# A change to a kernel

A Trainium2 kernel in raw Bass. Each change is traced through the code before it is run; then its result is given, and at the end why.

## The inputs

From the reference program:

~~~python
kernel_name = 'mk_decoder_postln_d1_seqx_r4_7557f7'
~~~

The reference program's inputs, by name, type and shape:

~~~text
x: float32 [16, 128, 1024]
ctx_4096: float32 [16, 128, 1024]
L0_attn_w_q: float32 [1024, 1024]
L0_attn_w_k: float32 [1024, 1024]
L0_attn_w_v: float32 [1024, 1024]
L0_attn_w_out: float32 [1024, 1024]
L0_xattn_weight: float32 [128, 128, 3]
L0_ffn_w_gate: float32 [2752, 1024]
L0_ffn_w_up: float32 [2752, 1024]
L0_ffn_w_down: float32 [1024, 2752]
~~~

## The kernel

This version passes the check below. Parts that the changes do not touch are left out, as marked.

~~~python
from contextlib import ExitStack
import numpy as np
import concourse.bass as bass
from concourse import mybir
P = 128
B, S, D = 16, 128, 1024
H, HD = 16, 64
KT = D // P
I = 2752
IT = -(-I // P)
HALF = 512
WCH = 16
# ... lines 13 to 38 left out
class Steps:
    def __init__(self, eng, sem):
        self.eng, self.sem, self.start, self.turn, self.n = eng, sem, 0, 0, 0
    def done(self, ins):
        ins.then_inc(self.sem, 1)
        self.n += 1
        return self.n
    def wait(self, n):
        self.eng.wait_ge(self.sem, self.start + self.turn + n)
    def loop(self, turn, per):
        self.start, self.turn, self.n, self.per = self.start + self.n, turn * per, 0, per
# ... lines 50 to 52 left out
        self.start, self.turn, self.n = self.start + turns * self.per, 0, 0
DVE_TURN = {"sum": 19, "cut": 25}
POOL_TURN = {"sum": 5, "cut": 5}
DVE_TURN2 = 19
def decoder(nc, x, xT_in, ctx, wqT, wkT, wvT, woT, w_ffn, conv_w, cos, sin, causal, ident, out):
# ... lines 58 to 60 left out
    with ExitStack() as stack:
# ... lines 62 to 65 left out
        ps = stack.enter_context(nc.psum_tensor("ps", [P, 8, HALF], F32))
# ... lines 67 to 71 left out
        weights = sb("weights", [P, 4 * KT + 2, D], F32)
        w_parts = weights[:, 0:4 * KT].rearrange("p j n -> p (j n)").bitcast(F16) \
            .rearrange("p (m k a n) -> p m k a n", m=4, k=KT, a=2)
        xres = weights[:, 4 * KT]
        oT = weights[:, 4 * KT + 1].bitcast(F16).rearrange("p (a t n) -> p a t n", a=2, t=KT)
# ... lines 77 to 111 left out
        undo_out = sb("undo_out", [P, 1], F32)
        undo = sb("undo", [P, 3, 2], F32)
# ... lines 114 to 118 left out
        qkT = sb("qkT", [P, 2, 4, P], F32)
# ... lines 120 to 170 left out
        w_high = sem("w_high")
        w_split = sem("w_split")
# ... lines 173 to 179 left out
        xres_loaded = sem("xres_loaded")
# ... lines 181 to 191 left out
        pj_full = [sem("pj_full0"), sem("pj_full1")]
        pj_free = [sem("pj_free0"), sem("pj_free1")]
        roped = sem("roped")
        scores_full = sem("scores_full")
# ... lines 196 to 201 left out
        oT_ready = sem("oT_ready")
# ... lines 203 to 244 left out
        out_stored = sem("out_stored")
        def wch_uses(b, mode, c):
            return b * (SUMS // 2) + c // 2 if mode == "sum" else b * (CUTS // 2) + (PASS * (SUMS - CUTS) // 2 + c // 2)
# ... lines 248 to 256 stand in the diff
        squares = idle_tern.bitcast(BF16)[:, 0:D]
        ones = idle_tern.bitcast(F32)[:, D // 2:D // 2 + P]
        def raw_wait(eng, n):
            m, t = (n - 2) // KT, (n - 2) % KT
            if n >= 2 and m < 3:
                if t == KT - 1 and m == 0:
                    eng.wait_ge(q1_full, 2)
                elif t == KT - 1:
                    eng.wait_ge(pj_full[1], m + 1)
                else:
                    eng.wait_ge(raw_used, (KT - 1) * m + t + 1)
        PJ, TR, SC, OB = 0, 2, 4, 6
        NORM = 4
        TH, AC = 4, 6
        def turns(eng, body, steps=None, per=None, alone=1):
            for mode, lo, hi in (("sum", 0, PASS), ("cut", PASS, B - 2)):
                body(lo, mode, True, True)
                if mode == "sum" and alone > 1:
                    for b in range(1, alone):
                        body(b, mode, True, True)
                    lo = alone - 1
# ... lines 278 to 283 left out
            body(B - 2, "plain", True, False)
            body(B - 1, "plain", False, False)
        block = stack.enter_context(nc.Block())
        @block.sync
        def _(sp):
# ... lines 289 to 306 left out
            sp.dma_start(sim_dram[:, 0, 0:1], zrow[0:B], allow_slow_non_contiguous=True).then_inc(sims_stored, 16)
# ... lines 308 to 316 left out
            def store_x1(n, src):
                sp.wait_ge(x1_ready, n + 1)
                sp.dma_start(x1_dram[bass.ds(n, 1)].rearrange("o s d -> s (o d)"), src).then_inc(x1_stored, 16)
            def turn(b, mode, has_next, has_next2):
# ... lines 321 to 331 left out
                second = isinstance(b, int) and b == 1
                if mode != "plain" and not second:
                    w_load(0)
                    w_load(1)
                if has_next2:
                    sp.wait_ge(parts_ready, b + 2)
                    if isinstance(b, int) and b == 0:
# ... lines 339 to 342 left out
                row = ctx[bass.ds(b, 1)].rearrange("o (p j) c -> p (o j) c", j=8)
                sp.dma_start(ctx9[:, 0:8], row).then_inc(ctx_loaded, 16)
                sp.dma_start(ctx9[0:P - 1, 8:9], row[1:P, 0:1]).then_inc(ctx_loaded, 16)
# ... lines 346 to 351 stand in the diff
                    sp.dma_start(xres, x[bass.ds(b, 1)].rearrange("o s d -> s (o d)")).then_inc(xres_loaded, 16)
                else:
                    for w in range(2):
                        sp.wait_ge(pj_full[w], pj_uses(B - 1, 5) + 1)
# ... lines 356 to 365 left out
                if has_next and not has_next2:
# ... lines 367 to 370 left out
                    sp.wait_ge(parts_ready, B)
# ... lines 372 to 383 left out
                if not has_next:
                    sp.wait_ge(pair_free[0], 1)
                    load_x1(1)
                    store_x1(b - 1, xres)
                sp.wait_ge(sims_ready, b + 1)
                for j, row in ((0, 1), (1, 2), (1, 0)):
                    off = 1 if row == 0 else 0
                    dst = sim_dram[bass.ds(b, 1), row, off:off + D].rearrange("o (p t) -> p (o t)", t=8)
# ... lines 392 to 398 stand in the diff
            sp.wait_ge(sims_stored, 16 * (3 * B + 1))
            def turn2(i, load):
                if load:
# ... lines 402 to 405 left out
                if isinstance(i, int) and i == B - 1:
                    for c in range(2):
                        half = slice(c * HALF, (c + 1) * HALF)
                        sp.wait_ge(out_ready, B + c)
# ... lines 410 to 414 left out
            with sp.Fori(1, B - 2) as i:
                turn2(i, True)
            turn2(B - 2, False)
            turn2(B - 1, False)
            sp.wait_ge(out_stored, 16 * (B + 1))
        @block.tensor
        def _(pe):
# ... lines 422 to 427 left out
            def product(bank, partsT, weights, half, split=None, tiles=range(KT)):
                for t in tiles:
                    if split is not None:
                        pe.wait_ge(w_split, split + t + 1)
                    for a, w in ((0, 0), (0, 1), (1, 0)):
                        ins = nc.tensor.matmul(ps[:, bank], partsT[:, a, t], weights[:, t, w, half * HALF:(half + 1) * HALF],
                                               start=(t == 0 and a + w == 0), stop=(t == KT - 1 and a == 1))
                return ins
            def qkv(n, j, part=None):
# ... lines 437 to 444 left out
                if part != 1:
                    pe.wait_ge(pj_free[j % 2], pj_uses(n, j))
                tiles = range(KT) if part is None else range(part * KT // 2, (part + 1) * KT // 2)
                ins = product(PJ + j % 2, xT, w_parts[:, m], half, tiles=tiles)
                if part != 0:
                    ins.then_inc(pj_full[j % 2], 1)
# ... lines 451 to 460 left out
            def xq_T(n, uses):
                pe.wait_ge(xq_ready, n + 1)
                if not (isinstance(uses, int) and uses == 0):
                    pe.wait_ge(pair_free[1], uses)
                bank = ps[:, 2].bitcast(BF16)
                for t in range(KT):
                    ins = nc.tensor.transpose(bank[:, t * P:(t + 1) * P], xq[:, t * P:(t + 1) * P], idb[:])
                ins.then_inc(pair_full[1], 1)
            def w_total(m):
                pe.wait_ge(w_squared, KT * (m + 1))
                if m >= 2:
                    pe.wait_ge(w_norm_sum, m - 1)
                nc.tensor.matmul(ps[:, NORM + m % 2, 0:KT], ones, wsq[:, m], start=True, stop=True).then_inc(w_norm, 1)
            def first_qkv(m):
                at = (PJ, TR, PJ)[m]
                if m == 2:
                    for half in range(2):
                        pe.wait_ge(pj_free[half], 1)
                for h in range(KT // 2):
# ... lines 480 to 483 left out
                    for xb, bank in ((v, at), (x_in, OB)) if m == 0 else ((v, at),):
                        if bank == OB and h == 0:
                            pe.wait_ge(x_loaded, 16)
# ... lines 487 to 492 stand in the diff
                                                       start=(t == 0), stop=(t == KT - 1))
                                if t == KT - 1 and bank == OB:
                                    ins.then_inc(q1_full, 1)
                                elif t == KT - 1:
# ... lines 497 to 504 stand in the diff
                def proj(j, part=None):
                    if has_next:
                        qkv(b + 1, j, part)
                def qk_T(u):
                    pe.wait_ge(roped, 4 if isinstance(b, int) and b == 0 else b * 4 + (2 * u + 2))
                    transposes(tr_pair(b, u), [s[:, (4 * u + t) * P:(4 * u + t + 1) * P] for s in (q, k) for t in range(4)])
                def scores(u):
                    for w in range(2):
                        pe.wait_ge(tr_free[w], tr_pair(b, u) + 1)
                    pe.wait_ge(scores_free, b * 4 + 2 * u)
                    if isinstance(b, int) and b == 0:
                        pe.wait_ge(w_norm_sum, 4)
                    for t in range(4):
                        for r in range(2):
                            ins = nc.tensor.matmul(ps[:, SC + r, t * P:(t + 1) * P], qkT[64 * r:64 * r + 64, 0, t],
                                                   qkT[64 * r:64 * r + 64, 1, t], start=True, stop=True)
                    ins.then_inc(scores_full, 1)
                def prob_T(u):
                    pe.wait_ge(prob_ready, b * 4 + (2 * u + 2))
                    transposes(tr_pair(b, 2 + u), [prob[:, r, t] for r in range(2) for t in range(4)])
                def pv(u):
                    for w in range(2):
                        pe.wait_ge(tr_free[w], tr_pair(b, 2 + u) + 1)
                    for c in range(2):
                        pe.wait_ge(pj_free[c], pj_uses(b, 4 + c) + 1)
                    pe.wait_ge(oT_ready, b * 2)
                    if isinstance(b, int) and b == 0:
                        pe.wait_ge(q1_free, u + 1)
                    if isinstance(b, int) and b == PASS and u == 0:
# ... lines 534 to 540 left out
                def out_proj(n, c, bank, split=None):
                    pe.wait_ge(oT_ready, n * 2 + 2)
                    product(bank + c, oT, w_parts[:, 3], c, split).then_inc(pj_full[c], 1)
                if not has_next:
                    qk_T(0)
                    pe.wait_ge(convw_ready, 1)
                    for c in range(2):
                        pe.wait_ge(pj_free[c], pj_out(b - 1))
                    conv(0, 0)
                    scores(0)
                    qk_T(1)
                    out_proj(b - 1, 0, OB)
                    scores(1)
                    prob_T(0)
                    out_proj(b - 1, 1, OB)
                    pe.wait_ge(pj_free[0], pj_out(b - 1) + 1)
                    pv(0)
                    prob_T(1)
                    pe.wait_ge(pj_free[1], pj_out(b - 1) + 1)
                    pv(1)
                    out_proj(b, 0, OB)
                    xq_T(0, 0)
                    out_proj(b, 1, OB)
                    return
                if isinstance(b, int) and b == 0:
                    qk_T(0)
                    proj(1)
                    scores(0)
                    qk_T(1)
                    proj(3)
                    scores(1)
# ... lines 572 to 590 stand in the diff
                    pe.wait_ge(oT_ready, b * 2)
                    nc.tensor.matmul(ps[:, OB, 0:3], ones, abs_sum[:, 0:3], start=True, stop=True).then_inc(abs_summed, 1)
                scores(0)
                qk_T(1)
                proj(1)
                scores(1)
                prob_T(0)
                proj(2)
                pv(0)
                proj(3)
                prob_T(1)
                proj(4)
                pv(1)
                proj(5)
# ... lines 605 to 611 stand in the diff
            for m in range(3):
                first_qkv(m)
            w_total(3)
            pe.wait_ge(const_in, 64)
            turns(pe, turn, alone=2)
            def turn2(i, has_next):
                pe.wait_ge(pair_free[1], i * 4 + 1)
                for c, (at, n) in enumerate(CHUNKS):
# ... lines 620 to 622 left out
                    for a, w8m in enumerate((gate8, up8)):
                        for t in range(KT):
                            ins = nc.tensor.matmul(ps[:, 2 * w + a, 0:n], xqT[:, t], w8m[:, t, at:at + n],
                                                   start=(t == 0), stop=(t == KT - 1))
                        ins.then_inc((gate_full, pair_full)[a][w], 1)
                if has_next:
                    conv(i + 1, i * 4 + 4)
                if isinstance(i, int) and i == 0:
                    pe.wait_ge(padded, 2)
                    for c in range(2):
                        pe.wait_ge(pj_free[c], pj_out(B - 1) + 1)
                for u, (lo, hi) in enumerate(HT_USES):
                    w = u % 2
                    if not (isinstance(i, int) and i == 0 and u < 2):
                        pe.wait_ge(trh_free[w], i * 2 + u // 2)
                    pe.wait_ge(hq_ready, i * 4 + HQ_NEEDS[u])
                    bank = ps[:, TH + w].bitcast(BF16)
                    for t in range(lo, hi):
                        ins = nc.tensor.transpose(bank[:, (t - lo) * P:(t - lo + 1) * P], hq[:, t * P:(t + 1) * P], idb[:])
                    ins.then_inc(trh_full[w], 1)
                if not (isinstance(i, int) and i == 0):
# ... lines 644 to 674 left out
        def _(act):
            def copy_bank(w, pair, dst):
                act.wait_ge(tr_full[w], pair + 1)
                nc.scalar.copy(dst, ps[:, TR + w].rearrange("p (t n) -> p t n", t=4)).then_inc(tr_free[w], 1)
            def high_x(n):
                act.wait_ge(x_scale, n + 1)
                act.wait_ge(pj_full[1], pj_uses(n - 1, 5) + 1)
                nc.scalar.mul(xT[:, 0].rearrange("p t n -> p (t n)"), x_in[:], xfit[:, 4:5]).then_inc(parts_high, 1)
            def v_chunk(n, c):
                act.wait_ge(pj_full[c], pj_uses(n, 4 + c) + 1)
                if isinstance(n, int) and n == 0:
                    act.wait_ge(w_scale, 3)
                    nc.scalar.mul(v[:, c * HALF:(c + 1) * HALF], ps[:, PJ + c], scale0[:, 2:3]) \
                        .then_inc(pj_free[c], 3 if c == 0 else 1)
                else:
                    act.wait_ge(pv_full, n * 2)
                    nc.scalar.mul(v[:, c * HALF:(c + 1) * HALF], ps[:, PJ + c], FOLD).then_inc(pj_free[c], 1)
# ... lines 692 to 695 left out
            def high_w(n):
                m, t = n // KT, n % KT
                act.wait_ge(w_scale, m + 1)
                raw_wait(act, n)
                if n >= 2:
                    act.wait_ge(w_split, n - 1)
                nc.scalar.mul(w_parts[:, m, t, 0], raw_w(n), wnorm[:, m, 2:3]).then_inc(w_high, 1)
# ... lines 703 to 707 left out
            def turn(b, mode, has_next, has_next2):
                first = isinstance(b, int) and b == 0
                def abs_chunk(c):
                    if mode == "sum":
                        act.wait_ge(wch_loaded[c % 2], b * (16 * SUMS // 2) + 16 * (c // 2 + 1))
                        nc.scalar.activation(wch[:, c % 2], wch[:, c % 2], ACT.Abs,
                                             accum_out=abs_part[:, bass.ds(b * SUMS + c, 1)]).then_inc(wch_free[c % 2], 1)
                def sign_chunk(c):
                    if mode == "cut":
                        n = (b - PASS) * CUTS + c
                        act.wait_ge(thr_table, 1)
                        if not (isinstance(n, int) and n == 0):
# ... lines 720 to 728 left out
                def exps(u):
                    for r in range(2):
                        act.wait_ge(max_ready, b * 4 + (2 * u + r + 1))
                        for t in range(4):
                            h = 8 * u + 2 * t + r
                            ins = nc.scalar.activation(prob[:, r, t], prob[:, r, t], ACT.Exp, scale=undo[:, 0, 0:1],
                                                       bias=negmax[:, r, t:t + 1], accum_out=rowsum[:, h:h + 1])
                        ins.then_inc(exp_ready, 1)
                def oT_high_part(u):
                    if u == 0:
                        act.wait_ge(pj_full[1], b * 4 + 3)
                    act.wait_ge(pv_full, b * 2 + (u + 1))
                    nc.scalar.copy(oT[:, 0, 4 * u:4 * u + 4], ps[:, OB + u].rearrange("p (t n) -> p t n", n=P)) \
                        .then_inc(oT_high, 1)
                def ctx_square():
                    act.wait_ge(ctx_loaded, b * 32 + 32)
                    act.wait_ge(dots_ready, b)
                    nc.scalar.square(sq[:], ctx9[:]).then_inc(ctx_squared, 1)
# ... lines 747 to 797 stand in the diff
                    abs_chunk(0)
                sign_chunk(0)
# ... lines 800 to 809 stand in the diff
                abs_chunk(2)
                abs_chunk(3)
                act.wait_ge(pv_full, b * 2 + 1)
                for w in range(2):
                    copy_bank(w, tr_pair(b, 3), probT[:, w])
                abs_chunk(4)
                abs_chunk(5)
                sign_chunk(2)
                prelude = has_next and not has_next2
                if prelude:
# ... lines 820 to 822 left out
                if not has_next:
                    round_x(0)
                    ctx_square()
                if has_next:
                    v_chunk(b + 1, 0)
                if prelude:
                    conv_high_part(0, 2)
                sign_chunk(3)
                if has_next2:
                    high_x(b + 2)
                if has_next:
                    v_chunk(b + 1, 1)
                sign_chunk(4)
                sign_chunk(5)
                abs_chunk(6)
                abs_chunk(7)
            def square(n):
                m, t = n // KT, n % KT
                act.wait_ge(w_in[m][t // 2] if n else w0_first, 16)
                if n:
                    act.wait_ge(w_squared, n)
                nc.scalar.activation(squares, raw_w(n), ACT.Square,
                                     accum_out=wsq[:, m, t:t + 1]).then_inc(w_squared, 1)
            for n in range(3 * KT):
                square(n)
            high_w(KT)
            for t in range(1, 6):
                high_w(KT + t)
                square(3 * KT + t - 1)
# ... lines 852 to 862 stand in the diff
            def turn2(i, has_next):
                for c, (at, n) in enumerate(CHUNKS):
                    w = c % 2
# ... lines 866 to 868 left out
                    if has_next and 1 <= c <= 3:
# ... lines 870 to 874 left out
                if has_next:
                    round_x(i + 1)
            turn2(0, True)
            with act.Fori(1, B - 1) as i:
                turn2(i, True)
            turn2(B - 1, False)
        @block.vector
        def _(dve):
# ... lines 883 to 885 left out
            def rope(n, j, at=None):
                raw = isinstance(n, int) and n == 1 and j in (0, 2)
                if raw:
                    dve.wait_ge(q1_full, j // 2 + 1)
                else:
                    dve.wait_ge(pj_full[j % 2], pj_uses(n, j) + 1)
                dve.wait_ge(roped, n * 4 + (j if at is None else at))
                src = ps[:, OB + j // 2 if raw else PJ + j % 2]
# ... lines 894 to 903 left out
                ins.then_inc(q1_free if raw else pj_free[j % 2], 1)
                if isinstance(n, int) and n == 1:
                    if raw:
                        dve.wait_ge(q1_free, j // 2 + 1)
                    else:
                        dve.wait_ge(pj_free[j % 2], pj_uses(n, j) + 1)
                    dve.wait_ge(tr_full[j % 2], tr_pair(0, j // 2) + 1)
# ... lines 911 to 913 left out
            def x_maximum(n):
                first = isinstance(n, int) and n == 0
                if first:
                    dve.wait_ge(x0_first, 16)
                    dve.wait_ge(x0_loaded, 16)
                else:
                    dve.wait_ge(x_loaded, n * 16)
                    dve.wait_ge(x_max_all, n)
                nc.vector.tensor_reduce(xfit[:, 0:1], v[:] if first else x_in[:], AX_X, ALU.max,
                                        apply_absolute_value=True).then_inc(x_max, 1)
            def x_factors(n):
                dve.wait_ge(x_max_all, n + 1)
                s = st.done(nc.vector.tensor_scalar(xfit[:, 1:2], xfit[:, 6:7], 1e-30, None, ALU.max))
                st.wait(s)
                s = st.done(power(xfit[:, 2:3], xfit[:, 1:2]))
                st.wait(s)
                s = st.done(nc.vector.reciprocal(xfit[:, 3:4], xfit[:, 2:3]))
                st.wait(s)
                nc.vector.tensor_scalar(xfit[:, 4:5], xfit[:, 3:4], FIT, None, ALU.mult).then_inc(x_scale, 1)
                s = st.done(nc.vector.tensor_scalar(xfit[:, 5:6], xfit[:, 2:3], 1.0 / FIT / FOLD, None, ALU.mult))
                st.wait(s)
            def x_undo(slot):
                st.done(nc.vector.scalar_tensor_tensor(out=undo[:, slot, 0:1], in0=xfit[:, 5:6], scalar=xfit[:, 5:6],
                                                       in1=wboth[:, 0:1], op0=ALU.mult, op1=ALU.mult))
                s = st.done(nc.vector.tensor_scalar(undo[:, slot, 1:2], xfit[:, 5:6], wboth[:, 1:2], None, ALU.mult))
                st.wait(s)
            def low_x(n):
                dve.wait_ge(parts_high, n + 1)
                high, low = (xT[:, a].rearrange("p t n -> p (t n)") for a in range(2))
                nc.vector.scalar_tensor_tensor(out=low, in0=x_in[:], scalar=xfit[:, 4:5], in1=high, op0=ALU.mult,
                                               op1=ALU.subtract).then_inc(parts_ready, 2 if isinstance(n, int) and n == 1 else 1)
# ... lines 945 to 1013 left out
            def split_w(m, tiles):
# ... lines 1015 to 1026 left out
            def turn(b, mode, has_next, has_next2):
# ... lines 1028 to 1039 left out
                def mask_max(u):
                    dve.wait_ge(scores_full, b * 2 + (u + 1))
                    dve.wait_ge(tr_full[1], b * 4 if u == 0 else tr_pair(b, 2) + 1)
                    for r in range(2):
                        n = b * 4 + (2 * u + r + 1)
                        nc.vector.tensor_tensor(prob[:, r], ps[:, SC + r].rearrange("p (t n) -> p t n", t=4),
                                                maskb[:].unsqueeze(1).broadcast_to([P, 4, P]), ALU.min).then_inc(scores_free, 1)
                        dve.wait_ge(scores_free, n)
                        s = st.done(nc.vector.tensor_reduce(negmax[:, r], prob[:, r], AX_X, ALU.max))
                        st.wait(s)
                        nc.vector.tensor_scalar(negmax[:, r], negmax[:, r], undo[:, 0, 0:1], -1.0, ALU.mult, ALU.mult) \
                            .then_inc(max_ready, 1)
                def normalise(u):
                    for r in range(2):
                        dve.wait_ge(exp_ready, b * 4 + (2 * u + r + 1))
                        sums = slice(8 * u + r, 8 * u + 8, 2)
                        st.wait(st.done(nc.vector.reciprocal(rinv[:, sums], rowsum[:, sums])))
                        nc.vector.tensor_tensor(prob[:, r], prob[:, r], rinv[:, sums].unsqueeze(2).broadcast_to([P, 4, P]),
                                                ALU.mult).then_inc(prob_ready, 1)
                def oT_low_part(u):
# ... lines 1060 to 1070 stand in the diff
                    dve.wait_ge(pj_full[c], pj_out(n) + 1)
                    half = res[:, c * HALF:(c + 1) * HALF]
                    nc.vector.scalar_tensor_tensor(out=half, in0=ps[:, bank + c], scalar=scalar, in1=half,
                                                   op0=ALU.mult, op1=ALU.add).then_inc(pj_free[c], 1)
                    dve.wait_ge(pj_free[c], pj_out(n) + 1)
                    return st.done(nc.vector.bn_stats(stats[:, c], half))
                def first_norm(n, res, s):
                    st.wait(s)
                    apart(dve)
                    s = st.done(nc.vector.bn_aggr(mv[:], stats[:].rearrange("p a b -> p (a b)")))
                    st.wait(s)
                    nc.vector.tensor_scalar(rstd[:, 0:1], mv[:, 1:2], EPS_LN, None, ALU.add).then_inc(var_ready, 1)
                    dve.wait_ge(rstd_ready, n + 1)
                    nc.vector.tensor_scalar(res, res, mv[:, 0:1], rstd[:, 1:2], ALU.subtract, ALU.mult) \
                        .then_inc(x1_ready, 1)
                def turn_last():
                    residual(0, 0)
                    mask_max(0)
                    norm_sums(x2n)
                    normalise(0)
                    mask_max(1)
                    dve.wait_ge(xres_loaded, b * 16)
                    residual_half(b - 1, 0, OB, xres, undo_out[:, 0:1])
                    normalise(1)
                    s = residual_half(b - 1, 1, OB, xres, undo_out[:, 0:1])
                    oT_low_part(0)
                    norm_x(1)
                    oT_low_part(1)
                    scale_x()
                    integers_x(0)
                    first_norm(b - 1, xres, s)
                    xqT_out(0)
                    ctx_norms()
                    dve.wait_ge(xres_last_loaded, 16)
                    residual_half(b, 0, OB, xres_last, undo[:, 0, 1:2])
                    ctx_dots()
# ... lines 1107 to 1145 stand in the diff
                    return
                prelude = not has_next2
                first_cut = isinstance(b, int) and b == PASS
                if first_cut:
                    threshold_sums()
                rope(b + 1, 0)
                mask_max(0)
                if first_cut:
                    thresholds()
                normalise(0)
                if prelude:
                    dve.wait_ge(convw_in, 16)
                    nc.vector.tensor_reduce(cfit[:, 0:1], convw, AX_X, ALU.max, apply_absolute_value=True).then_inc(conv_max, 1)
                rope(b + 1, 1)
                mask_max(1)
                ctx_norms()
                cut_chunk(0)
                normalise(1)
                if prelude:
                    dve.wait_ge(pj_full[0], pj_uses(b + 1, 2) + 1)
                    convw_factors()
                rope(b + 1, 2)
                if prelude:
                    dve.wait_ge(set_up2, 2)
                    weigh(0, 0)
                oT_low_part(0)
                if prelude:
                    weigh(0, 1)
                cut_chunk(1)
                rope(b + 1, 3)
                if prelude:
# ... lines 1177 to 1185 left out
                if prelude:
                    conv_low_part(0, 2)
                    ctx_dots()
                    st.wait(st.done(nc.vector.tensor_copy(undo_out[:], undo[:, 0, 1:2])))
                    st.wait(st.done(nc.vector.tensor_copy(undo[:, 0], undo[:, 1])))
# ... lines 1191 to 1196 left out
                dve.wait_ge(xres_loaded, b * 16 + 16)
# ... lines 1198 to 1200 left out
                st.wait(st.done(nc.vector.tensor_copy(undo[:, 0], undo[:, 1])))
# ... lines 1202 to 1218 left out
            def first_rope(j):
                m, half = j // 2, j % 2
                dve.wait_ge(pj_full[half], m + 1)
# ... lines 1222 to 1232 left out
                ins.then_inc(pj_free[half], 1)
                dve.wait_ge(pj_free[half], m + 1)
# ... lines 1235 to 1240 left out
            x_maximum(0)
            x_factors(0)
            st.done(nc.vector.tensor_copy(xfit[:, 7:8], xfit[:, 5:6]))
            st.wait(st.done(nc.vector.reciprocal(xfit[:, 8:9], xfit[:, 5:6])))
            x_maximum(1)
            x_factors(1)
# ... lines 1247 to 1249 left out
            low_x(1)
            w_factors(0)
            st.wait(st.done(nc.vector.tensor_tensor(scale0[:, 3:4], wnorm[:, 0, 2:3], scale0[:, 3:4], ALU.mult)))
            split_w(0, range(6))
            w_factors(1)
            split_w(0, range(6, KT))
# ... lines 1256 to 1258 left out
            split_w(1, range(1))
            first_rope(1)
            split_w(1, range(1, 4))
            w_factors(2)
            split_w(1, range(4, 6))
            first_rope(2)
            split_w(1, range(6, KT))
            first_rope(3)
            st.wait(st.done(nc.vector.scalar_tensor_tensor(out=wboth[:, 0:1], in0=wnorm[:, 0, 3:4], scalar=HD ** -0.5,
                                                           in1=wnorm[:, 1, 3:4], op0=ALU.mult, op1=ALU.mult)))
# ... lines 1269 to 1275 stand in the diff
                    dve.wait_ge(pair_free[c % 2], i * 4 + (2 + c // 2))
                    return st.done(nc.vector.tensor_reduce(hmax[:, c:c + 1], hbuf[:, at:at + n], AX_X, ALU.max,
                                                           apply_absolute_value=True))
                for c, (at, n) in enumerate(CHUNKS):
# ... lines 1280 to 1282 left out
                    nc.vector.scalar_tensor_tensor(out=hbuf[:, at:at + n], in0=ps[:, 2 * w + 1, 0:n], scalar=xscale[:, 2:3],
                                                   in1=silu[:, w, 0:n], op0=ALU.mult, op1=ALU.mult).then_inc(pair_free[w], 1)
                    if has_next and 1 <= c <= 3:
                        conv_low_part(i + 1, c - 1)
                    if has_next and c <= 2:
# ... lines 1288 to 1295 left out
                for a in range(4):
                    if a % 2 == 0:
                        dve.wait_ge(h_rounded, i * 2 + (a // 2 + 1))
                    elif a == 1:
# ... lines 1300 to 1302 left out
                for u, (lo, hi) in enumerate(HT_USES):
                    w = u % 2
                    if u == 2 and has_next:
# ... lines 1306 to 1315 left out
                if not has_next:
                    dve.wait_ge(out_stored, i * 16)
                    dve.wait_ge(x2_copied, i + 1)
                    for c in range(2):
                        half = slice(c * HALF, (c + 1) * HALF)
                        dve.wait_ge(acc_full, B + c)
# ... lines 1322 to 1328 left out
                    for c in range(2):
                        norm_out(y[:, c * HALF:(c + 1) * HALF], 2 * B).then_inc(out_ready, 1)
# ... lines 1331 to 1347 left out
        def _(pool):
            st = Steps(pool, pool_steps)
            def rope_add(n, j):
                pool.wait_ge(pj_free[j % 2], pj_uses(n, j) + 1)
                pool.wait_ge(tr_full[j % 2], tr_pair(n - 1, j // 2) + 1)
                nc.gpsimd.tensor_tensor((q, k)[j % 2][:, j // 2 * HALF:(j // 2 + 1) * HALF], rope_c[:], rope_s[:], ALU.add) \
                    .then_inc(roped, 1)
            def x_all(n):
                pool.wait_ge(x_max, n + 1)
                if not (isinstance(n, int) and n == 0):
# ... lines 1358 to 1367 left out
            def turn(b, mode, has_next, has_next2):
                prelude = has_next and not has_next2
                def first_rstd(n):
                    pool.wait_ge(var_ready, n + 1)
                    nc.gpsimd.tensor_tensor(rstd[:, 1:2], rstd[:, 0:1], expo[:, 0, 0:1], ALU.pow).then_inc(rstd_ready, 1)
                if not has_next:
                    for w in range(2):
                        pool.wait_ge(pj_full[w], pj_uses(B - 1, 5) + 1)
                    pool.wait_ge(sims_ready, b)
                    nc.gpsimd.memset(down8[64:P, IT - 1], 0.0).then_inc(padded, 1)
                    pool.wait_ge(padded, 1)
                    rstd_out(1)
# ... lines 1380 to 1391 stand in the diff
                if prelude:
                    pool.wait_ge(wch_free[1], 3 * WCH)
                    nc.gpsimd.memset(x1p[:, 0:1], 0.0).then_inc(set_up2, 1)
                    nc.gpsimd.memset(x1p[:, D + 1:D + 2], 0.0).then_inc(set_up2, 1)
                    pool.wait_ge(set_up2, 2)
                if has_next and not (isinstance(b, int) and b == 0):
                    rope_add(b + 1, 2)
                if has_next2 and not (isinstance(b, int) and b == 0):
                    x_all(b + 2)
                if has_next and not (isinstance(b, int) and b == 0):
                    rope_add(b + 1, 3)
                pool.wait_ge(dots_ready, b + 1)
# ... lines 1404 to 1410 left out
                s = st.done(nc.gpsimd.tensor_tensor(part[:, 8:16], dot[:], inv[:, 0:8], ALU.mult))
                st.wait(s)
                pool.wait_ge(sims_stored, b * 48 + 16)
# ... lines 1414 to 1425 stand in the diff
            with pool.Fori(0, B - 1) as i:
                rstd_out(i * 2 + 2)
# ... lines 1428 to 1430 left out
            rstd_out(2 * B)
def kernel(x, ctx_4096, L0_attn_w_q, L0_attn_w_k, L0_attn_w_v, L0_attn_w_out, L0_xattn_weight, L0_ffn_w_gate,
# ... lines 1433 to 1439 left out
    arrays = {
        "x": np.asarray(x),
        "xT_in": np.ascontiguousarray(np.asarray(x).reshape(B, S, KT, P).transpose(0, 3, 2, 1)).reshape(B, P, D),
# ... lines 1443 to 1460 left out
~~~

## The check

Each version is built for the chip and then run in the instruction-level simulator with its race detector on. The run must end, and the outputs must be finite and agree with the reference within bounds. A version can fail by a data race, a semaphore race, a deadlock, NaN or inf, wrong values, a read of memory that it has not written, or a refusal by the build. The simulator fills memory that was never written with NaN and refuses most reads of bytes that still belong to an earlier tile.

## Change 1, to the kernel above

~~~diff
--- before.py
+++ after.py
@@ -248,9 +248,13 @@
         def tr_pair(b, j):
             return b * 4 + j
         def pj_uses(n, j):
-            return j // 2 if isinstance(n, int) and n == 0 else n * 4 + (j // 2 - 1)
+            if isinstance(n, int) and n == 0:
+                return j // 2
+            return n * 4 + (j // 2 - 1) - (1 if isinstance(n, int) and n == 2 and j < 2 else 0)
         def pj_out(b):
-            return 4 * B - 1 if isinstance(b, int) and b == B - 1 else b * 4 + 6
+            if isinstance(b, int) and b in (0, B - 1):
+                return 7 if b == 0 else 4 * B - 1
+            return b * 4 + 6
         def raw_w(n):
             return weights[:, n + 2] if n < 4 * KT - 2 else wo_raw[:, n - (4 * KT - 2), 0:D]
         idle_tern = tern[:].rearrange("p a n -> p (a n)")
@@ -346,6 +350,7 @@
                 if second:
                     w_load(0)
                     w_load(1)
+                    store_x1(0, xres)
                 if has_next:
                     if not (isinstance(b, int) and b == 0):
                         sp.wait_ge(x1_stored, b * 16)
@@ -392,7 +397,7 @@
                     sp.dma_start(dst, cosines[:, j]).then_inc(sims_stored, 16)
                 if not has_next:
                     store_x1(b, xres_last)
-                elif has_next2:
+                elif has_next2 and not (isinstance(b, int) and b == 0):
                     store_x1(b, xres)
             turns(sp, turn, alone=2)
             sp.wait_ge(x1_stored, 16 * B)
@@ -487,6 +492,8 @@
                         for t in (2 * h, 2 * h + 1):
                             if m == 0 and bank == at and t == 1:
                                 pe.wait_ge(w_in[m][h], 16)
+                            if m == 0 and bank == OB and t == 3:
+                                w_total(0)
                             for half in range(2):
                                 ins = nc.tensor.matmul(ps[:, bank + half], xb[:, t * P:(t + 1) * P],
                                                        weights[:, KT * m + t + 2, half * HALF:(half + 1) * HALF],
@@ -497,8 +504,8 @@
                                     ins.then_inc(pj_full[half], 3 if m == 2 and half == 0 else 1)
                             if t < KT - 1 and bank == (OB if m == 0 else at):
                                 ins.then_inc(raw_used, 1)
-                        if m == 0 and bank == at and h % 2:
-                            w_total(h // 2)
+                        if m == 0 and bank == at and h == 3:
+                            w_total(1)
                     if m == 1 and h == 1:
                         w_total(2)
             def turn(b, mode, has_next, has_next2):
@@ -572,19 +579,36 @@
                     prob_T(0)
                     proj(4)
                     pv(0)
+                    proj(5, 0)
                     prob_T(1)
-                    proj(5, 0)
+                    proj(5, 1)
                     pv(1)
-                    proj(5, 1)
                     pe.wait_ge(roped, 6)
                     transposes(tr_pair(1, 0), [s[:, t * P:(t + 1) * P] for s in (q, k) for t in range(4)])
+                    return
+                if isinstance(b, int) and b == 1:
+                    proj(0)
+                    scores(0)
+                    qk_T(1)
+                    out_proj(0, 0, OB, 3 * KT)
+                    proj(1)
+                    scores(1)
+                    prob_T(0)
+                    out_proj(0, 1, OB)
+                    proj(2)
+                    for c in range(2):
+                        pe.wait_ge(pj_free[c], pj_out(0) + 1)
+                    pv(0)
+                    proj(3)
+                    prob_T(1)
+                    proj(4)
+                    pv(1)
+                    proj(5)
                     for c in range(2):
                         pe.wait_ge(pj_free[c], pj_out(b))
-                        pe.wait_ge(oT_ready, b * 2 + 2)
-                        product(PJ + c, oT, w_parts[:, 3], c, 3 * KT if c == 0 else None).then_inc(pj_full[c], 1)
+                        out_proj(b, c, PJ)
                     return
-                if not (isinstance(b, int) and b == 1):
-                    qk_T(0)
+                qk_T(0)
                 proj(0)
                 if isinstance(b, int) and b == PASS:
                     pe.wait_ge(abs_done, 1)
@@ -605,7 +629,7 @@
                 if has_next2:
                     for c in range(2):
                         pe.wait_ge(pj_free[c], pj_out(b))
-                        out_proj(b, c, PJ, 3 * KT if isinstance(b, int) and b == 0 and c == 0 else None)
+                        out_proj(b, c, PJ)
             pe.wait_ge(set_up, 1)
             pe.wait_ge(x0_first, 16)
             pe.wait_ge(w0_first, 16)
@@ -747,51 +771,52 @@
                 def turn_first():
                     for w in range(2):
                         copy_bank(w, tr_pair(0, 0), qkT[:, w])
-                    for n in range(2 * KT + 5, 3 * KT + 1):
+                    for n in range(2 * KT + 4, 3 * KT + 1):
                         high_w(n)
-                    abs_chunk(0)
                     act.wait_ge(scores_full, 1)
                     for w in range(2):
                         copy_bank(w, tr_pair(0, 1), qkT[:, w])
+                    abs_chunk(0)
                     exps(0)
                     high_w(3 * KT + 1)
-                    abs_chunk(1)
                     for w in range(2):
                         copy_bank(w, tr_pair(0, 2), probT[:, w])
                     exps(1)
                     high_w(3 * KT + 2)
                     oT_high_part(0)
+                    abs_chunk(1)
                     act.wait_ge(pv_full, 1)
                     for w in range(2):
                         copy_bank(w, tr_pair(0, 3), probT[:, w])
-                    abs_chunk(2)
+                    high_x(2)
                     high_w(3 * KT + 3)
+                    v_chunk(1, 0)
+                    v_chunk(1, 1)
                     oT_high_part(1)
-                    v_chunk(1, 0)
                     high_w(3 * KT + 4)
-                    v_chunk(1, 1)
+                    for w in range(2):
+                        copy_bank(w, tr_pair(1, 0), qkT[:, w])
                     for n in range(3 * KT + 5, 4 * KT):
                         high_w(n)
-                    high_x(2)
                     act.wait_ge(ctx_loaded, 32)
                     nc.scalar.square(sq[:], ctx9[:]).then_inc(ctx_squared, 1)
-                    abs_chunk(3)
+                    abs_chunk(2)
                 if first:
                     turn_first()
                     return
+                second = isinstance(b, int) and b == 1
+                if not second:
+                    for w in range(2):
+                        copy_bank(w, tr_pair(b, 0), qkT[:, w])
+                act.wait_ge(scores_full, b * 2 + 1)
                 for w in range(2):
-                    copy_bank(w, tr_pair(b, 0), qkT[:, w])
-                second = isinstance(b, int) and b == 1
+                    copy_bank(w, tr_pair(b, 1), qkT[:, w])
+                if second:
+                    abs_chunk(-5)
+                exps(0)
                 if second:
                     abs_chunk(-4)
                     abs_chunk(-3)
-                act.wait_ge(scores_full, b * 2 + 1)
-                for w in range(2):
-                    copy_bank(w, tr_pair(b, 1), qkT[:, w])
-                exps(0)
-                if second:
-                    abs_chunk(-2)
-                    abs_chunk(-1)
                 elif has_next:
                     ctx_square()
                 if not second:
@@ -800,10 +825,12 @@
                 act.wait_ge(pv_full, b * 2)
                 for w in range(2):
                     copy_bank(w, tr_pair(b, 2), probT[:, w])
+                exps(1)
                 if second:
+                    abs_chunk(-2)
+                    abs_chunk(-1)
                     ctx_square()
                     abs_chunk(0)
-                exps(1)
                 abs_chunk(1)
                 sign_chunk(1)
                 oT_high_part(0)
@@ -852,11 +879,10 @@
             for n in range(KT + 6, 2 * KT + 2):
                 high_w(n)
             square(3 * KT + 5)
+            square(3 * KT + 6)
             high_w(2 * KT + 2)
-            square(3 * KT + 6)
             high_w(2 * KT + 3)
             square(3 * KT + 7)
-            high_w(2 * KT + 4)
             v_chunk(0, 0)
             v_chunk(0, 1)
             turns(act, turn, alone=2)
@@ -1060,11 +1086,11 @@
                     dve.wait_ge(oT_high, b * 2 + (u + 1))
                     nc.vector.tensor_tensor(oT[:, 1, 4 * u:4 * u + 4], ps[:, OB + u].rearrange("p (t n) -> p t n", n=P),
                                             oT[:, 0, 4 * u:4 * u + 4], ALU.subtract).then_inc(oT_ready, 1)
-                def ctx_norms():
+                def ctx_norms(b=b):
                     dve.wait_ge(ctx_squared, b + 1)
                     dve.wait_ge(sims_ready, b)
                     nc.vector.reduce_sum(nsq[:], sq[:], AX_X).then_inc(norms_ready, 1)
-                def ctx_dots():
+                def ctx_dots(b=b):
                     dve.wait_ge(ctx_mult, b + 1)
                     nc.vector.reduce_sum(dot[:], sq[:, 0:8], AX_X).then_inc(dots_ready, 1)
                 def residual_half(n, c, bank, res, scalar):
@@ -1107,39 +1133,68 @@
                     s = residual_half(b, 1, OB, xres_last, undo[:, 0, 1:2])
                     first_norm(b, xres_last, s)
                 def turn_first():
+                    x_maximum(2)
+                    rope(1, 0)
                     w_factors(3)
-                    rope(1, 0)
-                    split_w(2, range(5, 7))
+                    split_w(2, range(4, 6))
                     rope(1, 1)
                     mask_max(0)
+                    split_w(2, range(6, 7))
+                    normalise(0)
                     split_w(2, range(7, KT))
-                    normalise(0)
+                    mask_max(1)
                     st.wait(st.done(nc.vector.tensor_tensor(wboth[:, 1:2], wnorm[:, 2, 3:4], wnorm[:, 3, 3:4], ALU.mult)))
                     x_undo(1)
                     st.wait(st.done(nc.vector.tensor_tensor(undo[:, 0, 1:2], xfit[:, 7:8], wboth[:, 1:2], ALU.mult)))
-                    x_maximum(2)
+                    rope(1, 3, 2)
                     split_w(3, range(1))
-                    mask_max(1)
-                    rope(1, 3, 2)
                     normalise(1)
                     rope(1, 2, 3)
+                    x_factors(2)
+                    x_undo(2)
+                    split_w(3, range(1, 2))
+                    low_x(2)
                     oT_low_part(0)
-                    split_w(3, range(1, 4))
+                    split_w(3, range(2, 4))
                     oT_low_part(1)
                     split_w(3, range(4, KT))
-                    x_factors(2)
+                    st.wait(st.done(nc.vector.tensor_copy(undo_out[:], undo[:, 0, 1:2])))
+                    st.wait(st.done(nc.vector.tensor_copy(undo[:, 0], undo[:, 1])))
+                    st.wait(st.done(nc.vector.tensor_copy(undo[:, 1], undo[:, 2])))
+                def turn_second():
+                    rope(2, 0)
+                    mask_max(0)
+                    ctx_norms(0)
+                    normalise(0)
+                    dve.wait_ge(xres_loaded, 16)
+                    residual_half(0, 0, OB, xres, undo_out[:, 0:1])
+                    ctx_dots(0)
+                    rope(2, 1)
+                    mask_max(1)
+                    normalise(1)
+                    s = residual_half(0, 1, OB, xres, undo_out[:, 0:1])
+                    rope(2, 2)
+                    first_norm(0, xres, s)
+                    oT_low_part(0)
+                    rope(2, 3)
+                    x_maximum(3)
+                    ctx_norms(1)
+                    oT_low_part(1)
+                    ctx_dots(1)
+                    x_factors(3)
                     x_undo(2)
-                    low_x(2)
-                    ctx_norms()
-                    dve.wait_ge(xres_loaded, 16)
-                    residual_half(0, 0, PJ, xres, undo[:, 0, 1:2])
-                    ctx_dots()
-                    s = residual_half(0, 1, PJ, xres, undo[:, 0, 1:2])
+                    low_x(3)
+                    dve.wait_ge(xres_loaded, 32)
+                    residual_half(1, 0, PJ, xres, undo[:, 0, 1:2])
+                    s = residual_half(1, 1, PJ, xres, undo[:, 0, 1:2])
                     st.wait(st.done(nc.vector.tensor_copy(undo[:, 0], undo[:, 1])))
                     st.done(nc.vector.tensor_copy(undo[:, 1], undo[:, 2]))
-                    first_norm(0, xres, st.n)
+                    first_norm(1, xres, st.n)
                 if first:
                     turn_first()
+                    return
+                if isinstance(b, int) and b == 1:
+                    turn_second()
                     return
                 if not has_next:
                     turn_last()
@@ -1269,7 +1324,7 @@
             st.wait(st.done(nc.vector.scalar_tensor_tensor(out=undo[:, 0, 0:1], in0=xfit[:, 7:8], scalar=xfit[:, 7:8],
                                                            in1=wboth[:, 0:1], op0=ALU.mult, op1=ALU.mult)))
             split_w(2, range(5))
-            turns(dve, turn, st, DVE_TURN)
+            turns(dve, turn, st, DVE_TURN, alone=2)
             def turn2(i, has_next):
                 def h_max(c):
                     at, n = CHUNKS[c]
@@ -1380,12 +1435,16 @@
                     first_rstd(b - 1)
                 if isinstance(b, int) and b == 0:
                     x_all(2)
+                    rope_add(2, 0)
                 elif has_next:
-                    rope_add(b + 1, 0)
+                    if not (isinstance(b, int) and b == 1):
+                        rope_add(b + 1, 0)
                     if prelude:
                         pool.wait_ge(conv_max, 1)
                         nc.gpsimd.partition_all_reduce(cfit[:, 1:2], cfit[:, 0:1], P, RMAX).then_inc(conv_max_all, 1)
                     rope_add(b + 1, 1)
+                    if isinstance(b, int) and b == 1:
+                        first_rstd(0)
                 pool.wait_ge(ctx_loaded, b * 32 + 32)
                 pool.wait_ge(norms_ready, b + 1)
                 nc.gpsimd.tensor_tensor(sq[:, 0:8], ctx9[:, 0:8], ctx9[:, 1:9], ALU.mult).then_inc(ctx_mult, 1)
@@ -1414,12 +1473,12 @@
                 apart(pool)
                 st.wait(st.done(nc.gpsimd.tensor_tensor(cosines[:, 0], part[:, 0:8], inv[:, 0:8], ALU.mult)))
                 nc.gpsimd.tensor_tensor(cosines[:, 1], part[:, 8:16], inv[:, 1:9], ALU.mult).then_inc(sims_ready, 1)
-                if not prelude:
+                if not prelude and not (isinstance(b, int) and b == 0):
                     first_rstd(b)
             x_all(0)
             x_all(1)
             pool.wait_ge(set_up, 3)
-            turns(pool, turn, st, POOL_TURN)
+            turns(pool, turn, st, POOL_TURN, alone=2)
             pool.wait_ge(pj_full[1], pj_out(B - 1) + 1)
             nc.gpsimd.memset(hq[:, I:IT * P], 0.0).then_inc(padded, 1)
             copy_x2(0)
~~~

### Trace

**Step 1. Hunks in order.**
- `pj_uses`/`pj_out`: n = 2, j < 2 lowered by one; `pj_out(0)` becomes 7 (semaphores pj_full/pj_free).
- SP: `store_x1(0, xres)` moves from turn 0 into turn 1, before xres is reloaded.
- PE prologue: `w_total(0)` moves (bank 4).
- PE turn 0: `proj(5)` halves move, out_proj leaves. Turn 1 gets its own body, with out_proj(0, c) in OB (banks 6, 7).
- PE generic tail: `split` argument dropped.
- ACT turn 0 and turn 1: abs_chunk, high_w, high_x, v_chunk and the copy of pair (1,0) reordered; `abs_chunk(-5)` added.
- ACT prologue: `square(3*KT+6)` earlier, `high_w(2*KT+4)` moved to turn 0.
- DVE: `ctx_norms`/`ctx_dots` take b; `turn_first` reordered; `turn_second` new; `alone=2`.
- Pool: rope_add(2,0) moved to turn 0, first_rstd(0) to turn 1, `alone=2`.

**Step 2. Projection counts.** Prologue: pj_full[0] takes 1, 1, 3 = 5, and pj_full[1] takes 3. pj_free[0] takes two first ropes plus 3 = 5; pj_free[1] takes 3. Sequence 1 has j = 0, 2 in OB, so bank 0 takes only j = 4 (full and free 6), and bank 1 takes j = 1, 3, 5 (6). In turn 1, proj(0) waits pj_free[0] >= pj_uses(2,0) = 8-1-1 = 6 and makes full[0] 7. out_proj(0,0,OB) makes it 8. proj(1) waits 6 and makes full[1] 7; out_proj(0,1) makes it 8. proj(2) waits pj_uses(2,2) = 8. DVE rope(2,0) waits 7 and frees 7; residual_half(0,0) waits `pj_out(0) + 1` = 8 and frees 8. Bank 1 does the same. After j = 2..5 each count is 10, equal to pj_out(1) = 10 as b*4+6. The new constants agree with the new order.

**Step 3. OB banks in turn 1.** Does out_proj(0,0,OB) overwrite pv results of turn 0 in bank 6? `out_proj` waits `oT_ready, n * 2 + 2` = 2, which both oT_low_part calls of turn 0 give after their reads. pv(0) of turn 1 rewrites OB: the added loop waits pj_free[c] >= 8 on both banks, after both residual halves read them. Closed.

**Step 4. ACT indices and weight order.** abs_chunk(-5), b = 1, with SUMS taken as 8 (chunks 0 to 7 appear): slot (-5)%2 = 1, wait 64+16*(-3+1) = 32, column 3. Turn 0 ends at chunk 2, so chunk 3 comes next, then 4, 5, 6, 7. No chunk is lost. The prologue's high_w reaches 2*KT+3 and turn_first begins at 2*KT+4, so none is skipped. Pair (1,0) is copied once, in turn 0; `if not second` skips it in turn 1. tr_free is 5 before scores(0) of turn 1, as it waits for.

**Step 5. Does turn 0 get through?** ACT high_x(2) needs x_scale 3, from DVE x_factors(2), which follows normalise(1) and rope(1,2,3). Before high_x(2), ACT waits for pv_full 1 and pair (0,3). PE prob_T(1) needs prob_ready 4 from normalise(1), and proj(5,0) before it needs pj_free[1] = 5 from rope(1,3,2), which is ahead of normalise(1) on DVE. low_x(2) follows high_x(2). Nothing here closes a cycle in the printed lines.

**Step 6. roped in turns 0 and 1.** Sequence 0 gives 4 (qk_T(0) for b = 0 waits 4). Sequence 1 gives 5 to 8 (PE waits 6 for two of them). Sequence 2 comes from Pool's rope_add: (2,0) gives 9, (2,1) gives 10, (2,2) gives 11, (2,3) gives 12. DVE rope waits `roped, n * 4 + j`: rope(2,0) 8, rope(2,1) 9, rope(2,2) 10, rope(2,3) 11.

**Step 7. Pool and DVE together, first part.** Pool turn 0: x_all(2), rope_add(2,0) (pj_free[0] 7, tr_full[0] 5), then norms_ready >= 1. DVE turn_second runs rope(2,0), mask_max(0), ctx_norms(0), giving norms_ready 1. Pool issues ctx_mult 1; for b = 0 it skips rope_add(1,·) and waits dots_ready 1. DVE ctx_dots(0) supplies it after residual_half(0,0). Pool finishes with sims_ready 1. DVE rope(2,1) waits roped 9, already given. Pool turn 1: rope_add(2,1) gives 10. DVE then runs mask_max(1), normalise(1), residual_half(0,1), rope(2,2) on roped 10, and first_norm(0), which raises var_ready to 1. Pool's added `first_rstd(0)` answers with rstd_ready 1. All proceeds.

**Step 8. Pool and DVE, second part.** Which is Pool's next instruction after `first_rstd(0)`? The printed lines are `pool.wait_ge(ctx_loaded, b * 32 + 32)`, then `pool.wait_ge(norms_ready, b + 1)`, here 2, then the ctx_mult product, and only after that `rope_add(b + 1, 2)`. The hunk's twelve old lines fill 1380 to 1391 exactly, so nothing hidden lies between.

DVE, after first_norm(0): oT_low_part(0), `rope(2, 3)`, `x_maximum(3)`, `ctx_norms(1)`. rope(2,3) waits roped >= 11, which is rope_add(2,2). rope_add(2,2) stands behind norms_ready >= 2. norms_ready 2 comes from `nc.vector.reduce_sum(nsq[:], ...).then_inc(norms_ready, 1)` in ctx_norms(1), which stands behind rope(2,3) on the same DVE queue.

Could another increment give either value? ctx_norms(0) was used for norms_ready 1, and no other printed line increments it. roped 11 needs a third add of sequence 2; for n = 1 DVE does its own adds, and from n = 2 Pool's rope_add does. The generic turn puts ctx_norms() before rope(b+1, 2), which matches Pool's order; turn_second does not. The Trainium skill's PSUM page says VectorE and GpSimdE queues are strict FIFO, so neither engine can pass its wait. The cycle stands.

**Step 9. Remaining places.** xres: x1_ready 1 follows first_norm(0), and SP's store_x1(0) waits it before the reload to xres_loaded 32; x1_stored b*16 = 16 then guards the reload. undo_out is copied in turn 0 before undo[:,0] is replaced, each copy with st.wait. `w_total(0)` before the x_in product at t = 3 needs only w_squared 8, from ACT squares. The new operands keep their engines: no GpSimd operand is in PSUM. DVE_TURN counts cover looped turns only, and `alone=2` puts turn 1 outside the loop.

**Step 10. Weighing.** The count changes and bank sharing hold. The ordering of rope(2,3) ahead of ctx_norms(1) meets Pool's norms_ready wait ahead of rope_add(2,2), independently of timing. The forecast is a hang in turn 1: DVE stuck on roped 11, Pool stuck on norms_ready 2, and the rest waiting behind them. No earlier race shows in the printed lines.

Verdict before the run: it deadlocks (chance of passing: 4 in 100).

### Result

The version failed with a data race.

~~~text
RaceCondition: Single-core race (core 0)
READ(weights) without proper synchronization with prior op WRITE(weights) which is Activation instruction #51, but this READ is only synchronized with Activation instructions through #49.
Prior Instruction I-3527 : ACT Activation wait:S[w_split]>=21 out=[dt.float16@weights_set+45056:[[69632, 128], [1, 1024]]] in=[dt.float32@weights_set+24576:[[34816, 128], [1, 1024]], 0, dt.float32@wnorm_set+10:[[16, 128], [1, 1]], 0] func=ActivationFunctionType.Identity  update:S[w_high]++1
Current Instruction I-4594 : DVE TensorScalarPtr wait:S[w_high]>=13 out=[dt.float16@weights_set+41984:[[69632, 128], [1, 1024]]] in=[dt.float32@weights_set+22528:[[34816, 128], [1, 1024]], dt.float32@wnorm_set+10:[[16, 128], [1, 1]], dt.float16@weights_set+40960:[[69632, 128], [1, 1024]]] op0=AluOpType.mult reverse0=False op1=AluOpType.subtract reverse1=False apply_transpose=False is_tensor_scalar_addr=False is_scalar_tensor_tensor=True is_tensor_tensor_scan=False negate_second_output=False  update:S[w_split]++1
~~~

## Trying a fix

The write is `high_w(22)`: it waits w_split 21 and puts its high half over row 22 (24576/1024 is its raw row 24), where `raw_w(20)` lies. The read is the low half of tile 20: raw row 22, waiting w_high 13, which likely counts from tile KT. The prologue's `split_w(2, range(5))` has already done tile 20 and raised w_split to 21. The added `split_w(2, range(4, 6))` in turn_first does it again, and nothing orders that read before the overwrite. Each tile must be split once; since the change moved `high_w(2 * KT + 4)` to turn 0, the prologue range should end at 4. Step 8's deadlock is separate: `ctx_norms(1)` must precede `rope(2, 3)`, because Pool waits norms_ready 2 before the rope_add that gives roped 11.

~~~diff
--- before.py
+++ after.py
@@ -1177,7 +1177,7 @@
                     first_norm(0, xres, s)
                     oT_low_part(0)
+                    ctx_norms(1)
                     rope(2, 3)
                     x_maximum(3)
-                    ctx_norms(1)
                     oT_low_part(1)
                     ctx_dots(1)
@@ -1324,5 +1324,5 @@
             st.wait(st.done(nc.vector.scalar_tensor_tensor(out=undo[:, 0, 0:1], in0=xfit[:, 7:8], scalar=xfit[:, 7:8],
                                                            in1=wboth[:, 0:1], op0=ALU.mult, op1=ALU.mult)))
-            split_w(2, range(5))
+            split_w(2, range(4))
             turns(dve, turn, st, DVE_TURN, alone=2)
             def turn2(i, has_next):
~~~

Tiles 16 to 19 are now split in the prologue and 20 to 23 in turn 0, so w_split 21 means that row 22 has been read. `ctx_norms(1)` needs ctx_squared 2, which ACT gives before the oT_high_part that `oT_low_part(0)` awaits, and sims_ready 1, which Pool gives in turn 0; the cycle opens. The remaining risk is another race in the reordered first two turns, resting partly on left-out lines such as the chunk loads. Chance of passing: 72 in 100.

The patched version passed the check.

The pass confirms that the two edits suffice together; neither ran alone, so the hang of step 8 was not shown by a run, nor was the patched version run on a chip. It cures the double split. It gives up nothing of the change but the place of `rope(2, 3)` and `x_maximum(3)` ahead of `ctx_norms(1)`. The count of w_high from KT remains a guess at left-out lines, marked likely.

## Why change 1 failed

The rule comes from the code: for the splits, a raw tile is dead once its first split is counted, because `high_w(n)` waits `w_split` >= n - 1 and then writes where `raw_w(n - 2)` lies. Before the change `turn_first` started at tile 5, where the prologue's range ended, so each tile had one split.

A chip could be harmed too (not run): where `high_w(22)` lands first, the low part is recomputed from overwritten bytes. The extra increment also lets `high_w(23)` overwrite raw 21 before tile 5 is split.

The trace in hindsight. The place no step worked through is the pair `split_w(2, range(5))` and `split_w(2, range(4, 6))`. Step 1 recorded the DVE changes in turn 0 only as "`turn_first` reordered". Step 4 checked that no `high_w` tile was skipped, but never made the same list for the splits, and step 5 walked turn 0 without them. Listing the tiles gives 0 to 4, then 4 and 5, 6, 7: nine splits for eight tiles. The `n + 2` in `raw_w` and the wait `n - 1` in `high_w` then show the overwritten source.

The cycle of step 8 follows from the printed order, but turn 1 was never reached, because the race in turn 0 comes first. Ranking it as the first fault was the error, and step 10's sentence that no earlier race shows in the printed lines is false: both `split_w` calls, `raw_w` and the wait in `high_w` are printed. The patched version does not have that cycle.

To carry over. When a change shifts the boundary of work shared between a prologue and a turn body, list every index each engine handles across both, including the unchanged prologue call. Where another engine reuses a source once its index is counted, a repeated index may reread overwritten bytes, and its extra increment can release the next source too early.
